# A change to a kernel

A Trainium2 kernel in Tile for eight cores. Each change is traced through the code before it is run; then its result is given, and at the end why.

## The inputs

From the reference program:

~~~python
kernel_name = 'mk_conv_seq_d1_conv_nchw256_8f67ee'
_drawn_inputs = setup_float32
def setup_float32(seed: int = 0):
    np.random.seed(seed)
    _w = jnp.asarray
    def _rec_inputs():
        import jax
        import jax.numpy as jnp
        _gk = jax.random.key(0)
        x = 7.22e-05 + 1 * jax.random.normal(jax.random.fold_in(_gk, 1), (32, 256, 32, 32), jnp.float32)
        return x
    x = _rec_inputs()
    def _L0_conv_setup():
        import jax, jax.numpy as jnp
        import numpy as np
        GROUPS = 8
        EPS = 1e-05
        def _group_norm(x, w, b):
            B, C, H, W = x.shape
            xr = x.reshape(B, GROUPS, C // GROUPS, H, W)
            mean = xr.mean(axis=(2, 3, 4), keepdims=True)
            var = xr.var(axis=(2, 3, 4), keepdims=True)
            h = (xr - mean) * jax.lax.rsqrt(var + EPS)
            h = h.reshape(B, C, H, W)
            return h * w[None, :, None, None] + b[None, :, None, None]
        key = jax.random.key(0)
        ks = jax.random.split(key, 4)
        B, C, H, W = (32, 256, 32, 32)
        x = jax.random.normal(ks[0], (B, C, H, W), dtype=jnp.float32)
        norm_w = jnp.ones((C,), dtype=jnp.float32)
        norm_b = jnp.zeros((C,), dtype=jnp.float32)
        qkv_w = jax.random.normal(ks[1], (3 * C, C), dtype=jnp.float32) * (1.0 / np.sqrt(C))
        qkv_b = jnp.zeros((3 * C,), dtype=jnp.float32)
        proj_w = jax.random.normal(ks[2], (C, C), dtype=jnp.float32) * (1.0 / np.sqrt(C))
        proj_b = jnp.zeros((C,), dtype=jnp.float32)
        return {'x': x, 'norm_w': norm_w, 'norm_b': norm_b, 'qkv_w': qkv_w, 'qkv_b': qkv_b, 'proj_w': proj_w, 'proj_b': proj_b}
    _L0_conv_all = _L0_conv_setup()
    _L0_conv_in = {k: v for k, v in _L0_conv_all.items() if k in ('norm_w', 'norm_b', 'qkv_w', 'qkv_b', 'proj_w', 'proj_b', )}
    del _L0_conv_all
    return {
        "x": x,
        "L0_conv_norm_w": _L0_conv_in["norm_w"],
        "L0_conv_norm_b": _L0_conv_in["norm_b"],
        "L0_conv_qkv_w": _L0_conv_in["qkv_w"],
        "L0_conv_qkv_b": _L0_conv_in["qkv_b"],
        "L0_conv_proj_w": _L0_conv_in["proj_w"],
        "L0_conv_proj_b": _L0_conv_in["proj_b"],
    }
def setup_float32(seed=0):
    import zlib
    import numpy as np
    out = dict(_drawn_inputs(seed))
    spreads = {'L0_conv_norm_w': (1.0, 0.2),
     'L0_conv_norm_b': (0.0, 0.1),
     'L0_conv_qkv_b': (0.0, 0.1),
     'L0_conv_proj_b': (0.0, 0.1)}
    factors = {}
    for name, (base, spread) in spreads.items():
        noise = np.random.default_rng([zlib.crc32(name.encode()), seed]).standard_normal(out[name].shape)
        drawn = base * np.exp(spread * noise) if base else spread * noise
        out[name] = jnp.asarray(drawn.astype(out[name].dtype))
    for name, factor in factors.items():
        out[name] = (out[name] * factor).astype(out[name].dtype)
    return out
def setup_inputs():
    return {k: jnp.asarray(v).astype(jnp.bfloat16) for k, v in setup_float32(0).items()}
~~~

## The kernel

This version passes the check below.

~~~python
import itertools
from concourse import mybir
from concourse import bass
from concourse.libnrt import PhysicalAddress, get_dma_mask_from_physical, logical_to_physical_core_id
from concourse.masks import make_identity
BF = mybir.dt.bfloat16
F32 = mybir.dt.float32
ALU = mybir.AluOpType
ACTF = mybir.ActivationFunctionType
ENG = mybir.EngineType
NB = 4
BLOCKS = [(b, q, 512) for b in range(NB - 1) for q in (0, 512)][:-1]
BLOCKS += [(NB - 2, q, 256) for q in (512, 768)]
BLOCKS += [(NB - 1, q, 256) for q in range(0, 1024, 256)]
NCH = len(BLOCKS)
WHOLE = 4
OWN_SEM = NCH - 2
CHUNKS = [c for n in range(NCH) for c in ([(n, (0, 1))] if n < WHOLE else [(n, (0,)), (n, (1,))])]
LN_SAFE = 40.0
def input_shard_spec():
    return {}
def target_of(arm):
    rank = arm.logical % 8
    pa = PhysicalAddress.from_phys(
        logical_to_physical_core_id(arm.logical - rank, arm.node_id_4), node_id=arm.node_id_4
    )
    return rank, pa
def kernel(tc, ins, outs):
    nc = tc.nc
    x = ins["x"].rearrange("b c h w -> b c (h w)")
    out = outs[0].rearrange("b c h w -> b c (h w)")
    with (
        tc.sbuf_pool(name="big", bufs=1) as big,
        tc.sbuf_pool(name="work", bufs=2) as work,
        tc.psum_pool(name="ps", bufs=2) as ps,
        tc.manual_schedule(engines={ENG.PE, ENG.Activation, ENG.DVE, ENG.Pool, ENG.SP}),
    ):
        land = [big.tile([128, 7, 2, nq] if n < WHOLE else [128, 2, 7, nq], BF, name=f"land{n}") for n, (_, _, nq) in enumerate(BLOCKS[:-1])]
        nq = BLOCKS[-1][2]
        tail0 = big.tile([128, 7, nq], BF, name="tail0")
        tail1 = big.tile([128, 7, nq + NCH], BF, name="tail1")
        final = big.tile([128, 2 * nq + NCH], BF, name="final")
        flags = tail1[:, :, nq:]
        mine = final[:, 2 * nq:]
        xt = [big.tile([128, 2, 1024], BF, name=f"xt{b}") for b in range(NB)]
        wqkv = big.tile([128, 6, 256], BF, name="wqkv")
        wp = big.tile([128, 2, 256], BF, name="wp")
        vrow = big.tile([14, 128], BF, name="vrow")
        nc.scalar.preload_act_table_set("natural_log_exp_and_others")
        for arm in tc.SwitchCoreId([ENG.SP, ENG.Activation], n=128):
            src = x[arm.logical % 8 * NB].rearrange("(h p) n -> p h n", p=128)
            nc.sync.dma_start(out=xt[0][:, 0:1], in_=src[:, 0:1])
            for i in range(2):
                nc.scalar.dma_start(out=xt[0][:, 1:2, i * 512:(i + 1) * 512], in_=src[:, 1:2, i * 512:(i + 1) * 512])
        def load_vec(eng, r0, name):
            src = ins[name].rearrange("(t p) -> t p", p=128)
            eng.dma_start(out=vrow[r0:r0 + src.shape[0], :], in_=src)
        w_src = ins["L0_conv_qkv_w"].rearrange("(t p) c -> p t c", p=128)
        load_vec(nc.sync, 0, "L0_conv_norm_w")
        nc.sync.dma_start(out=wqkv[:, 0:4], in_=w_src[:, 0:4])
        nc.sync.dma_start(out=wqkv[:, 4:6], in_=w_src[:, 4:6])
        nc.sync.dma_start(out=wp[:], in_=ins["L0_conv_proj_w"].rearrange("(t p) c -> p t c", p=128))
        warm = big.tile([128, 256], BF, name="warm")
        nc.vector.memset(warm[:], 0.0)
        ident = big.tile([128, 128], BF, name="ident")
        make_identity(nc, ident[:])
        load_vec(nc.gpsimd, 2, "L0_conv_norm_b")
        load_vec(nc.gpsimd, 4, "L0_conv_qkv_b")
        load_vec(nc.gpsimd, 10, "L0_conv_proj_b")
        G = big.tile([128, 128], F32, name="G")
        nc.vector.memset(G[:], 0.0)
        for g in range(4):
            eng = nc.vector if g < 2 else nc.gpsimd
            eng.memset(G[32 * g:32 * g + 32, 32 * g:32 * g + 32], 1.0 / 32)
        ones = big.tile([128, 128], BF, name="ones")
        nc.gpsimd.memset(ones[:], 1.0)
        spare = work.tile([128, 8, 512], BF, name="P", tag="P")
        junk = spare[:, 0:2, :].rearrange("p a n -> p (a n)")
        nc.gpsimd.memset(flags, 0.0)
        def mm_tile(dt=F32, n=512):
            return ps.tile([128, n], dt, name="mm", tag="mm", bufs=4)
        def sp_tile(dt=F32, n=2 * 512):
            return ps.tile([128, n], dt, name="sp", tag="sp", bufs=2)
        wps = sp_tile(F32, 512)
        def warm_up(k):
            for _ in range(2 * k):
                nc.tensor.matmul(wps[:, 0:256], lhsT=warm[:, 0:128], rhs=warm[:, 0:256], start=True, stop=True)
        warm_up(9)
        M32 = big.tile([128, 2, 256], F32, name="M32")
        Mbf = big.tile([128, 2, 256], BF, name="Mbf")
        W32 = big.tile([128, 2, 256], F32, name="W32")
        Wbf = big.tile([128, 2, 256], BF, name="Wbf")
        wpT = big.tile([128, 2, 256], BF, name="wpT")
        vec = big.tile([128, 12], F32, name="vec")
        vecb = big.tile([128, 12], BF, name="vecb")
        cst = big.tile([128, 4], F32, name="cst")
        vt = [big.tile([128, 8, 256], BF, name=f"vt{i}") for i in range(2)]
        state = [dict() for _ in range(NB)]
        late = []
        def flush():
            todo = sorted(late, key=lambda t: t[0])
            late.clear()
            for _, f in todo:
                f()
        def moments(bs):
            mv = work.tile([128, 2, len(bs), 2], F32, name="mv", tag=f"mv{len(bs)}", bufs=1)
            for i, b in enumerate(bs):
                state[b].update(mv=mv[:, :, i, :], all=mv)
        def stats_dve(b, h):
            s = state[b]
            st = work.tile([128, 2, 6], F32, name="st", tag="st")
            for i in range(2):
                nc.vector.bn_stats(st[:, i, :], xt[b][:, h, i * 512:(i + 1) * 512])
            nc.vector.bn_aggr(s["mv"][:, :, h], st[:].rearrange("p a s -> p (a s)"))
            mean, square = s["mv"][:, 0, h:h + 1], s["mv"][:, 1, h:h + 1]
            nc.vector.scalar_tensor_tensor(square, mean, mean, square, op0=ALU.mult, op1=ALU.add)
        def stats_act(b, h):
            s = state[b]
            nc.scalar.activation(junk, xt[b][:, h, :], ACTF.Identity, scale=1.0 / 1024,
                                 accum_out=s["mv"][:, 0, h:h + 1])
            nc.scalar.activation(junk, xt[b][:, h, :], ACTF.Square, scale=1.0 / 32,
                                 accum_out=s["mv"][:, 1, h:h + 1])
        Gbf = big.tile([128, 128], BF, name="Gbf")
        def split(bs):
            m = 4 * len(bs)
            state[bs[0]]["terms"] = terms = work.tile([128, 3, m], BF, name="terms", tag=f"terms{m}", bufs=1)
            rest = state[bs[0]]["all"][:].rearrange("p s b h -> p (s b h)")
            for i in range(3):
                nc.gpsimd.tensor_copy(terms[:, i, :], rest)
                if i < 2:
                    left = work.tile([128, m], F32, name="left", tag=f"left{m}")
                    nc.gpsimd.tensor_tensor(left[:], rest, terms[:, i, :], op=ALU.subtract)
                    rest = left[:]
        def group(bs, first=None, meanwhile=None):
            m = 2 * len(bs)
            gps = mm_tile(F32, 2 * m)
            if len(bs) > 1:
                for i in range(3):
                    nc.tensor.matmul(gps[:], lhsT=Gbf[:], rhs=state[bs[0]]["terms"][:, i, :], start=(i == 0), stop=(i == 2))
            else:
                nc.tensor.matmul(gps[:], lhsT=G[:], rhs=state[bs[0]]["all"][:].rearrange("p s b h -> p (s b h)"),
                                 start=True, stop=True)
            if first:
                first()
            v2, r, a, gm = (work.tile([128, m], F32, name=k, tag=f"{k}{m}") for k in ("v2", "r", "a", "gm"))
            mb = work.tile([128, m], BF, name="mb", tag=f"mb{m}")
            nc.vector.tensor_copy(gm[:], gps[:, 0:m])
            nc.vector.tensor_mul(v2[:], gm[:], gm[:])
            nc.vector.scalar_tensor_tensor(v2[:], gps[:, m:2 * m], 1e-5, v2[:], op0=ALU.add, op1=ALU.subtract)
            nc.scalar.activation(v2[:], v2[:], ACTF.Ln)
            nc.scalar.activation(r[:], v2[:], ACTF.Exp, scale=-0.5)
            nc.gpsimd.tensor_copy(mb[:], gm[:])
            if meanwhile:
                meanwhile()
            for i, b in enumerate(bs):
                hs = slice(2 * i, 2 * i + 2)
                nc.gpsimd.tensor_tensor(a[:, hs], r[:, hs], vec[:, 0:2], op=ALU.mult)
                state[b].update(r=r[:, hs], a=a[:, hs], mb=mb[:, hs])
        def scale_one(b, key, src, urgent=False):
            s = state[b]
            s[key] = dst = work.tile([128, 2, 256], BF, name=key, tag=key)
            for h in range(2):
                if urgent:
                    nc.vector.tensor_scalar(dst[:, h, :], src[:, h, :], s["r"][:, h:h + 1], vec[:, h:h + 1],
                                            op0=ALU.mult, op1=ALU.mult)
                else:
                    eng = nc.vector if key == "Mb" else nc.gpsimd
                    eng.tensor_scalar_mul(dst[:, h, :], src[:, h, :], s["a"][:, h:h + 1])
        def offset(b, key, w, k):
            s = state[b]
            ups = mm_tile(F32, 2)
            for h in range(2):
                for c in range(2):
                    nc.tensor.matmul(ups[:, h:h + 1], lhsT=s[w][:, c, h * 128:(h + 1) * 128],
                                     rhs=s["mb"][:, c:c + 1], start=(c == 0), stop=(c == 1))
            s[key] = u = work.tile([128, 2], F32, name=key, tag=key, bufs=3)
            nc.vector.tensor_sub(u[:], cst[:, 2 * k:2 * k + 2], ups[:])
            if k == 0:
                nc.vector.tensor_mul(u[:], u[:], s["a"])
        def proj_t(b, q, h):
            s = state[b]
            if "t" not in s:
                s["t"] = work.tile([128, 2, 1024], BF, name="t", tag="t")
            p = mm_tile()
            for c in range(2):
                nc.tensor.matmul(p[:], lhsT=s["Mb"][:, c, h * 128:(h + 1) * 128],
                                 rhs=xt[b][:, c, q * 512:(q + 1) * 512], start=(c == 0), stop=(c == 1))
            return p
        def evac_t(b, q, h, p):
            s = state[b]
            dst = s["t"][:, h, q * 512:(q + 1) * 512]
            if h:
                nc.vector.tensor_scalar(dst, p[:], s["a"][:, h:h + 1], s["ut"][:, h:h + 1],
                                        op0=ALU.mult, op1=ALU.add)
            else:
                nc.scalar.activation(dst, p[:], ACTF.Identity, scale=s["a"][:, h:h + 1], bias=s["ut"][:, h:h + 1])
        def proj_v(b, j):
            s = state[b]
            p = mm_tile()
            for jj in range(2):
                for c in range(2):
                    nc.tensor.matmul(p[:, jj * 256:(jj + 1) * 256],
                                     lhsT=xt[b][:, c, (2 * j + jj) * 128:(2 * j + jj + 1) * 128],
                                     rhs=s["Wb"][:, c, :], start=(c == 0), stop=(c == 1))
            dst = vt[b % 2][:, 2 * j:2 * j + 2, :]
            copy = nc.vector.tensor_copy if j % 2 else nc.scalar.copy
            late.append((0, lambda: copy(dst, p[:].rearrange("p (j n) -> p j n", j=2))))
        blk = [dict() for _ in range(NCH)]
        def scores(n):
            b, q0, nq = BLOCKS[n]
            s = state[b]
            P = work.tile([128, 8, nq], BF, name="P", tag="P")
            A = work.tile([128, 2, nq], BF, name="A", tag="A")
            D = work.tile([128, nq], BF, name="D", tag="D")
            blk[n].update(P=P, D=D)
            def add(k):
                if k == 1:
                    nc.vector.tensor_add(A[:], P[:, 0:2, :], P[:, 2:4, :])
                else:
                    nc.vector.tensor_add(A[:], A[:], P[:, 2 * k:2 * k + 2, :])
            def fold():
                nc.vector.tensor_add(D[:], A[:, 0, :], A[:, 1, :])
            g = 1024 // nq
            for k in range(8 // g):
                sp = sp_tile()
                for jj in range(g):
                    j = g * k + jj
                    for c in range(2):
                        nc.tensor.matmul(sp[:, jj * nq:(jj + 1) * nq], lhsT=xt[b][:, c, j * 128:(j + 1) * 128],
                                         rhs=s["t"][:, c, q0:q0 + nq], start=(c == 0), stop=(c == 1))
                flush()
                nc.scalar.activation(P[:, g * k:g * k + g, :], sp[:].rearrange("p (j n) -> p j n", j=g),
                                     ACTF.Exp, scale=1.0 / 16)
                for m in range(g * k // 2, g * (k + 1) // 2):
                    if m and (n < NCH - 1 or m == 1):
                        late.append((1.2 if m == 3 else 1, lambda m=m: add(m)))
                        if m == (1 if n == NCH - 1 else 3):
                            late.append((1.4, fold))
                yield
        def attend(n, cc):
            b, q0, nq = BLOCKS[n]
            P, D = blk[n]["P"], blk[n]["D"]
            last = n == NCH - 1
            if last:
                og = [final[:, 0:nq], final[:, nq:2 * nq]]
            else:
                og = work.tile([128, 2, nq], BF, name="og" if n < OWN_SEM else f"og{n}", tag="og" if n < OWN_SEM else f"og{n}",
                               bufs=3 if n < OWN_SEM else 1)
                blk[n]["og"] = og
                og = [og[:, 0, :], og[:, 1, :]]
            rz = work.tile([128, 512], F32, name="rz", tag="rz")
            def invert(zb):
                ln = work.tile([128, 512], F32, name="ln", tag="ln")
                nc.scalar.activation(ln[:, 0:nq], zb[:, 0:nq], ACTF.Ln)
                nc.scalar.activation(rz[:, 0:nq], ln[:, 0:nq], ACTF.Exp, scale=-1.0)
                late.append((1 if last else 3, lambda: nc.vector.tensor_reduce(
                    mine[:, n:n + 1], ln[:, 0:nq], axis=mybir.AxisListType.X, op=ALU.max, apply_absolute_value=True)))
            if n >= OWN_SEM:
                first = 0 if last else 1
                xu = big.tile([128, 2 - first, nq], F32, name=f"xu{n}")
                for h in range(first, 2):
                    nc.gpsimd.tensor_scalar(xu[:, h - first, :], xt[b][:, h, q0:q0 + nq], state[b]["uo"][:, h:h + 1], None, op0=ALU.add)
            def finish(h, p):
                o = work.tile([128, 512], F32, name="o", tag="o")
                if last or (h and n >= OWN_SEM):
                    cuts = [slice(q, q + nq // 2) for q in (0, nq // 2)]
                    parts = p
                    for c, part in zip(cuts, parts):
                        nc.vector.tensor_mul(o[:, c], part, rz[:, c])
                    for c in cuts:
                        nc.vector.tensor_tensor(og[h][:, c], o[:, c], xu[:, h - first, c], op=ALU.add)
                    ship(n, (h,), cc)
                    return
                nc.vector.tensor_mul(o[:, 0:nq], p[:, 0:nq], rz[:, 0:nq])
                def complete():
                    nc.vector.scalar_tensor_tensor(og[h], o[:, 0:nq], state[b]["uo"][:, h:h + 1],
                                                   xt[b][:, h, q0:q0 + nq], op0=ALU.add, op1=ALU.add)
                    hs = next(hs for m, hs in CHUNKS if m == n and h in hs)
                    if h == hs[-1]:
                        ship(n, hs, cc)
                return complete
            def finish_between():
                done = []
                at = (1.3, 1.5) if n == NCH - 3 else (2, 2)
                late.append((at[0], lambda: done.append(finish(1, p))))
                late.append((at[1], lambda: done[0]()))
            def row_sums():
                zb = mm_tile()
                parts = [D[:], *(P[:, j, :] for j in range(4, 8))] if last else [D[:]]
                for i, part in enumerate(parts):
                    nc.tensor.matmul(zb[:, 0:nq], lhsT=ones[:], rhs=part, start=(i == 0), stop=(i == len(parts) - 1))
                late.append((0, lambda: invert(zb)))
            def by_halves(h):
                half = nq // 2
                ends = [mm_tile(F32, half) for _ in range(2)]
                for i, p in enumerate(ends):
                    for j in range(8):
                        nc.tensor.matmul(p[:], lhsT=vt[b % 2][:, j, h * 128:(h + 1) * 128],
                                         rhs=P[:, j, i * half:(i + 1) * half], start=(j == 0), stop=(j == 7))
                    if i:
                        late.append((2, lambda: finish(h, [p[:] for p in ends])))
                    yield
            if last:
                row_sums()
            for h in range(2):
                if last or (h and n >= OWN_SEM):
                    yield from by_halves(h)
                    continue
                p = mm_tile()
                for jq in range(2):
                    for j in range(4 * jq, 4 * jq + 4):
                        nc.tensor.matmul(p[:, 0:nq], lhsT=vt[b % 2][:, j, h * 128:(h + 1) * 128], rhs=P[:, j, :],
                                         start=(j == 0), stop=(j == 7))
                        if (n, h, j) == (NCH - 2, 0, 5):
                            row_sums()
                    if h == 0 and jq == 1:
                        if n < NCH - 2:
                            row_sums()
                        late.append((2, lambda p=p: (finish(0, p) or (lambda: None))()))
                    elif h == jq == 1:
                        finish_between()
                    yield
        owed = []
        def ship(n, hs, cc):
            b, q0, nq = BLOCKS[n]
            k = CHUNKS.index((n, hs))
            h0, h1 = hs[0], hs[-1] + 1
            last = n == NCH - 1
            if last:
                src, dst = ((final[:, 0:nq], tail0[:]), (final[:, nq:], tail1[:]))[h0]
                own, lands = final[:, 0:2 * nq].rearrange("p (h n) -> p h n", h=2), [dst[:, :, 0:nq]]
            else:
                og = blk[n]["og"]
                src, dst = (og[:], land[n][:]) if n < WHOLE else (og[:, h0, :], land[n][:, h0])
                own = og[:]
                lands = [land[n][:, :, h] if n < WHOLE else land[n][:, h] for h in hs]
            if h1 == 2:
                nc.sync.dma_start(out=out[b, :, q0:q0 + nq].rearrange("(h p) n -> p h n", p=128), in_=own)
            out_r = out.rearrange("(r b) (h p) n -> b h p r n", b=NB, p=128)
            def store(eng, r0, r1):
                for h, t in zip(hs, lands):
                    eng.dma_start(out=out_r[b, h, :, r0:r1, q0:q0 + nq], in_=t[:, r0 - 1:r1 - 1])
            split, end = n >= NCH - 2, (n, hs) == CHUNKS[-1]
            parts = [(1, 4, cc.sems[k]), (4, 8, cc.sems[k + 4])] if split else [(1, 8, cc.sems[k])]
            def expect(arm, r0, r1, sem):
                tot = 0
                for r in range(r0, r1):
                    peer = logical_to_physical_core_id(arm.logical + r, arm.node_id_4)
                    tot += get_dma_mask_from_physical(peer, arm.pa.phys).bit_count()
                cc.wait_inc(sem, tot, acquire=[dst[:, r0 - 1:r1 - 1]])
            if split and (last or h0):
                owed.append((nc.scalar, expect, store, *parts[0]))
            if last or not split:
                owed.append((nc.sync, expect, store, *parts[-1]))
            if last and not end:
                engines = [ENG.Pool]
            else:
                engines = [ENG.Pool, ENG.SP, ENG.Activation] if end else [ENG.Pool, ENG.SP]
            for arm in tc.SwitchCoreId(engines, n=128):
                rank, pa = target_of(arm)
                if rank:
                    mask = get_dma_mask_from_physical(arm.pa.phys, pa.phys)
                    done = cc.sems[len(CHUNKS) + 4 + (mask.bit_count() == 16)] if n >= OWN_SEM else None
                    sem = next(sem for r0, r1, sem in parts if r0 <= rank < r1)
                    cc.remote_dma(dst[:, rank - 1], src, remote_sem=sem, pid=pa.pnc, routing_id=pa.rid,
                                  dma_engine_mask=mask, local_sem=done)
                    if done is not None:
                        cc.wait_inc(done, mask.bit_count(), acquire_for_writing=[src], block_collective=end)
                else:
                    if n == 0:
                        cc.wait_entry_barrier(synchronizes=[*(t[:] for t in land), tail0[:], tail1[:]])
                    if split and not last:
                        for part in parts[h0:]:
                            expect(arm, *part)
                            store(nc.sync, *part[:2])
                    elif end or not last:
                        for eng, wait, put, r0, r1, sem in owed:
                            wait(arm, r0, r1, sem)
                            put(eng, r0, r1)
            if end or not split:
                owed.clear()
        def run(*streams):
            todo = [[0, k, g] for k, g in streams]
            first = todo[0]
            while todo:
                st = min(todo, key=lambda t: (t[0] + (0.1 if t is first else 0.5)) / t[1])
                st[0] += 1
                if next(st[2], "end") == "end" or st[0] == st[1]:
                    for _ in st[2]:
                        pass
                    todo.remove(st)
        with tc.collective(replica_groups=[list(range(8))], shared_outs=[*(t[:] for t in land), tail0[:], tail1[:]], sems=len(CHUNKS) + 6) as cc:
            moments([0])
            stats_act(0, 0)
            stats_dve(0, 1)
            for b in range(1, NB):
                nc.vector.memset(xt[b][:, 0:2, 0:1], 0.0)
            for arm in tc.SwitchCoreId([ENG.SP], n=128):
                for b in range(1, NB):
                    nc.sync.dma_start(out=xt[b][:], in_=x[arm.logical % 8 * NB + b].rearrange("(h p) n -> p h n", p=128))
            mps = [mm_tile(F32, 256), sp_tile(F32, 256)]
            def product(h, o):
                nc.tensor.matmul(mps[h][:], lhsT=wqkv[:, o, h * 128:(h + 1) * 128], rhs=wqkv[:, 2 + o, :],
                                 start=(o == 0), stop=(o == 1))
            tps = mm_tile(BF)
            product(1, 0)
            product(1, 1)
            vps = mm_tile(BF, 16)
            nc.tensor.transpose(vps[:, 0:12], vrow[0:12, :], ident[0:12, 0:12])
            nc.vector.tensor_copy(vec[:], vps[:, 0:12])
            nc.scalar.activation(W32[:, 1, :], mps[1][:], ACTF.Copy, scale=vec[:, 1:2])
            def other_half():
                product(0, 0)
                product(0, 1)
                for o in range(2):
                    for t in range(2):
                        nc.tensor.transpose(tps[:, o * 256 + t * 128:o * 256 + (t + 1) * 128],
                                            wp[:, t, o * 128:(o + 1) * 128], ident[:])
                nc.scalar.copy(M32[:, 0, :], mps[0][:])
            def cast():
                nc.vector.tensor_copy(wpT[:], tps[:].rearrange("p (h n) -> p h n", h=2))
                nc.gpsimd.tensor_copy(vecb[:], vec[:])
                nc.vector.tensor_copy(Mbf[:, 1, :], mps[1][:])
                nc.gpsimd.tensor_copy(Mbf[:, 0, :], M32[:, 0, :])
            group([0], other_half, cast)
            warm_up(3)
            gw = mm_tile()
            for h in range(2):
                for o in range(2):
                    nc.tensor.matmul(gw[:, h * 256:(h + 1) * 256], lhsT=wqkv[:, 4 + o, h * 128:(h + 1) * 128],
                                     rhs=wpT[:, o, :], start=(o == 0), stop=(o == 1))
            cps = mm_tile(F32, 2)
            for h in range(2):
                hs = slice(h * 128, (h + 1) * 128)
                for o in range(2):
                    nc.tensor.matmul(cps[:, h:h + 1], lhsT=wqkv[:, 2 + o, hs], rhs=vecb[:, 4 + o:5 + o],
                                     start=(o == 0), stop=False)
                for c in range(2):
                    nc.tensor.matmul(cps[:, h:h + 1], lhsT=Mbf[:, c, hs], rhs=vecb[:, 2 + c:3 + c],
                                     start=False, stop=(c == 1))
            s = state[0]
            s["Mb"] = work.tile([128, 2, 256], BF, name="Mb", tag="Mb")
            nc.vector.tensor_scalar(s["Mb"][:, 0, :], M32[:, 0, :], s["r"][:, 0:1], vec[:, 0:1], op0=ALU.mult, op1=ALU.mult)
            nc.scalar.activation(s["Mb"][:, 1, :], W32[:, 1, :], ACTF.Copy, scale=s["r"][:, 1:2])
            nc.vector.tensor_copy(cst[:, 0:2], cps[:])
            nc.scalar.copy(W32[:], gw[:].rearrange("p (h n) -> p h n", h=2))
            offset(0, "ut", "Mb", 0)
            p00 = proj_t(0, 0, 0)
            p01 = proj_t(0, 0, 1)
            evac_t(0, 0, 0, p00)
            nc.scalar.copy(M32[:, 1, :], mps[1][:])
            evac_t(0, 0, 1, p01)
            p10 = proj_t(0, 1, 0)
            p11 = proj_t(0, 1, 1)
            evac_t(0, 1, 0, p10)
            scale_one(0, "Wb", W32, True)
            evac_t(0, 1, 1, p11)
            nc.gpsimd.tensor_copy(Wbf[:], W32[:])
            nc.gpsimd.tensor_copy(Gbf[:], G[:])
            def const_v():
                cps = mm_tile(F32, 2)
                for h in range(2):
                    hs = slice(h * 128, (h + 1) * 128)
                    for o in range(2):
                        nc.tensor.matmul(cps[:, h:h + 1], lhsT=wpT[:, o, hs], rhs=vecb[:, 8 + o:9 + o],
                                         start=(o == 0), stop=False)
                    for c in range(2):
                        nc.tensor.matmul(cps[:, h:h + 1], lhsT=Wbf[:, c, hs], rhs=vecb[:, 2 + c:3 + c],
                                         start=False, stop=(c == 1))
                nc.vector.tensor_add(cst[:, 2:4], cps[:], vec[:, 10:12])
                offset(0, "uo", "Wb", 1)
                yield
            def stats(b, bs):
                if b == bs[0]:
                    moments(bs)
                for h in range(2):
                    stats_dve(b, h)
                    if h and b == bs[-1] and len(bs) > 1:
                        split(bs)
                    yield
            def pause():
                yield
            def groups(bs):
                group(bs)
                yield
            def scales(b):
                scale_one(b, "Mb", M32)
                scale_one(b, "Wb", W32)
                yield
            def make_t(b):
                for q in range(2):
                    for h in range(2):
                        if q + h == 0:
                            p = proj_t(b, 0, 0)
                            offset(b, "ut", "Mb", 0)
                        else:
                            p = proj_t(b, q, h)
                        late.append((0, lambda q=q, h=h, p=p: evac_t(b, q, h, p)))
                        yield
            def make_v(b):
                for j in range(4):
                    proj_v(b, j)
                    if b and j == 1:
                        offset(b, "uo", "Wb", 1)
                    yield
            def s_len(n):
                return 8 * BLOCKS[n][2] // 1024
            for n in range(NCH):
                b, q0, nq = BLOCKS[n]
                if n == 2:
                    flush()
                streams = [(s_len(n), scores(n))]
                if n:
                    streams.append((4, attend(n - 1, cc)))
                if n == 0:
                    streams.append((5, itertools.chain(make_v(0), const_v())))
                    streams.append((3, itertools.chain(pause(), stats(1, [1]))))
                elif n == 1:
                    streams.append((8, itertools.chain(pause(), groups([1]), pause(), scales(1), make_t(1))))
                    streams.append((2, stats(2, [2, 3])))
                elif q0 == 0:
                    if b < NB - 1:
                        streams.append((4, make_v(b)))
                    else:
                        streams.append((2, vs))
                    if n == 2:
                        streams.append((5, itertools.chain(stats(3, [2, 3]), pause(), pause(), groups([2, 3]))))
                    elif b + 1 < NB:
                        streams.append((1, scales(b + 1)))
                elif q0 >= 512 and b + 1 < NB:
                    if q0 == 512:
                        ts = make_t(b + 1)
                    if n == 3:
                        streams.append((6, itertools.chain(scales(2), pause(), ts)))
                        run(*streams)
                        continue
                    streams.append((nq // 128, itertools.islice(ts, nq // 128)))
                    if q0 > 512:
                        vs = make_v(b + 1)
                        streams.append((2, itertools.islice(vs, 2)))
                run(*streams)
            for _ in attend(NCH - 1, cc):
                flush()
            top = big.tile([128, 2], F32, name="top")
            safe = big.tile([128, 1], mybir.dt.int32, name="safe")
            nc.vector.tensor_reduce(top[:, 0:1], flags, axis=mybir.AxisListType.XY, op=ALU.max)
            nc.vector.tensor_reduce(top[:, 1:2], mine, axis=mybir.AxisListType.X, op=ALU.max)
            nc.vector.tensor_scalar(safe[:], top[:, 0:1], top[:, 1:2], LN_SAFE, op0=ALU.max, op1=ALU.is_le)
        def redo(b):
            xf = xt[0]
            nc.sync.dma_start(out=xf[:], in_=x[bass.ds(b, 1)].rearrange("o (h p) n -> p (o h) n", p=128))
            k = 0
            s = state[0] = dict()
            moments([k])
            for h in range(2):
                stats_dve(k, h)
            group([k])
            scale_one(k, "Mb", M32)
            scale_one(k, "Wb", W32)
            offset(k, "ut", "Mb", 0)
            offset(k, "uo", "Wb", 1)
            for q in range(2):
                for h in range(2):
                    evac_t(k, q, h, proj_t(k, q, h))
            for j in range(4):
                proj_v(k, j)
                flush()
            with tc.For_i(0, 1024, 128) as q0:
                qs = bass.ds(q0, 128)
                sp = sp_tile()
                for g in range(2):
                    for c in range(2):
                        nc.tensor.matmul(sp[:, g * 512:(g + 1) * 512], lhsT=s["t"][:, c, qs],
                                         rhs=xf[:, c, g * 512:(g + 1) * 512], start=(c == 0), stop=(c == 1))
                m = work.tile([128, 1], F32, name="m", tag="m")
                z = work.tile([128, 1], F32, name="z", tag="z")
                nc.vector.tensor_reduce(m[:], sp[:], axis=mybir.AxisListType.X, op=ALU.max)
                nc.vector.tensor_scalar_mul(m[:], m[:], -1.0 / 16)
                both = work.tile([128, 8, 512], BF, name="P", tag="P")
                P = both[:, 0:2, :].rearrange("p a n -> p (a n)")
                PT = both[:, 2:4, :].rearrange("p a n -> p (a n)")
                nc.scalar.activation(P, sp[:], ACTF.Exp, scale=1.0 / 16, bias=m[:], accum_out=z[:])
                nc.vector.reciprocal(z[:], z[:])
                nc.vector.tensor_scalar_mul(P, P, z[:])
                pp = sp_tile(BF, 1024)
                for j in range(8):
                    nc.tensor.transpose(pp[:, j * 128:(j + 1) * 128], P[:, j * 128:(j + 1) * 128], ident[:])
                nc.scalar.copy(PT, pp[:])
                og = work.tile([128, 2, 128], BF, name="og", tag="og", bufs=3)
                for h in range(2):
                    av = mm_tile()
                    for j in range(8):
                        nc.tensor.matmul(av[:, 0:128], lhsT=vt[k % 2][:, j, h * 128:(h + 1) * 128],
                                         rhs=PT[:, j * 128:(j + 1) * 128], start=(j == 0), stop=(j == 7))
                    nc.vector.scalar_tensor_tensor(og[:, h, :], av[:, 0:128], s["uo"][:, h:h + 1], xf[:, h, qs],
                                                   op0=ALU.add, op1=ALU.add)
                nc.sync.dma_start(out=out[bass.ds(b, 1), :, qs].rearrange("o (h p) n -> p (o h) n", p=128), in_=og[:])
        ok = nc.values_load(safe[0:1, 0:1], min_val=0, max_val=1)
        with tc.If(ok == 0, preferred_fallthrough_block=False):
            with tc.For_i(0, NB * 8, 1) as b:
                redo(b)
~~~

## The check

Each version is built for the chip and then run in the instruction-level simulator with its race detector on. The run must end, and the outputs must be finite and agree with the reference within bounds. A version can fail by a data race, a semaphore race, a deadlock, NaN or inf, wrong values, a read of memory that it has not written, or a refusal by the build. The simulator fills memory that was never written with NaN and refuses most reads of bytes that still belong to an earlier tile. Tile gives a tile its slot at its first write; tiles of one tag take their slots in the order in which the code first writes them, while other ready work may be reordered; a deadlock over slots is found when the kernel is built.

## Change 1, to the kernel above

~~~diff
--- before.py
+++ after.py
@@ -1,6 +1,7 @@
 import itertools
 from concourse import mybir
 from concourse import bass
+from concourse.bass_isa import ReduceOp
 from concourse.libnrt import PhysicalAddress, get_dma_mask_from_physical, logical_to_physical_core_id
 from concourse.masks import make_identity
 BF = mybir.dt.bfloat16
@@ -285,6 +286,11 @@
                 late.append((at[0], lambda: done.append(finish(1, p))))
                 late.append((at[1], lambda: done[0]()))
             def row_sums():
+                if n < NCH - 2:
+                    zs = rz
+                    nc.gpsimd.partition_all_reduce(zs[:, 0:nq], D[:], 128, ReduceOp.add)
+                    late.append((0, lambda: invert(zs)))
+                    return
                 zb = mm_tile()
                 parts = [D[:], *(P[:, j, :] for j in range(4, 8))] if last else [D[:]]
                 for i, part in enumerate(parts):
~~~

### Trace

1. Hunk 1 imports `ReduceOp` from `concourse.bass_isa`. Hunk 2 puts a branch in `row_sums` for `n < NCH - 2`: `zs = rz` (tag "rz", F32 [128,512], `bufs=2`), a Pool `partition_all_reduce` from `D` (tag "D", BF16 [128,nq]) into `zs[:, 0:nq]`, and a late `invert(zs)`. The `zb` PSUM tile (tag "mm") and its ones-matmul vanish for those blocks.

2. Which blocks? `BLOCKS` has 6-1=5 entries of 512, two of 256 in image 2, then four of 256 in image 3: NCH=11. Blocks 0 to 8 branch: 0 to 4 with nq=512, 5 to 8 with nq=256. Block 9 reaches `row_sums` at `(n, h, j) == (NCH - 2, 0, 5)` and block 10 uses `if last`; both keep the matmul. Every slice lies within rz's 512 columns.

3. Is the sum the same quantity? Before, `lhsT=ones` of 128x128 gave every output partition the sum of D over 128 partitions in fp32. An all-reduce with add over 128 channels gives each partition that same column sum. D already folds eight key blocks through A: P pairs 0 to 3, then A[0]+A[1]. The output is F32. The input stays BF16, as before.

4. Are the operands legal on Pool? The Trainium skill's PSUM page denies Pool any PSUM access. `rz` comes from `work.tile` and `D` too; both are SBUF, so the evacuation question does not arise. The GPSIMD page names cross-partition reduction as this engine's work. Whether the builder accepts BF16 in with F32 out for this call, or needs a Q7 library beside `remote_dma`, the Trainium skill does not say; this stays a residual risk.

5. Is D written before the Pool read in code order? At the last trip of `scores(n)`, `fold` is queued at 1.4. `run` for block n+1 picks scores first: its key is 0.1/4=0.025 or 0.1/2=0.05, against 0.5/4=0.125 for attend and 0.0625 for the 8-step stream. That first scores step calls `flush()`, so add(3) at 1.2 and fold precede attend's second step, where `row_sums` runs. For n+1=2 an earlier `flush()` does it. The DVE write to Pool read is a tracked tile dependency.

6. Who writes rz first now? Previously it was the ACT Exp; now the Pool reduce. Then `invert(zs)`: Ln reads `zb[:, 0:nq]`, which is rz, into `ln`; Exp reads ln and overwrites rz. Does Exp destroy sums still needed? The only other reader of the log sum is `tensor_reduce`, and it takes `ln`, not rz. Exp depends on Ln through ln, so the overwrite follows the read. The closure's parameter is the same tile, and `zs` is local per call.

7. Do the multiplies see the reciprocal? `invert` is queued at 0, finish(0) at 2 in the same attend step, and finish(1) at 2 (or 1.3 for n=8) later. The sorted flush emits Pool, Ln, Exp, then `tensor_mul`, so DVE takes rz after Exp.

8. Slots: rz(2) reuses a slot of rz(0). Its last reader, finish(1) of block 0, flushes in the first step of scores(2), while the Pool write for block 2 comes during scores(3). D(2)'s fold is flushed in scores(3), while D(0)'s Pool read was emitted during scores(1). Both releases precede the claims. At block 8, rz and D follow the same distance; blocks 9 and 10 claim after their predecessors' readers were emitted. Tag "mm" merely loses one claimant per block among four slots.

9. Can Pool's in-order queue close a cycle? Before reduce(n) stand gains, `tensor_scalar_mul`, and remote sends of earlier blocks. Those sends wait on og from DVE work emitted earlier. The first send waits on the entry barrier in `ship(0)`, flushed during scores(2); reduce(0) and reduce(1)'s predecessors need no later peer data. Waits on `done` begin only at n >= 9, after all nine reduces. Every wait points backwards in the code. A slow reduce delays, without blocking forever.

10. Does the Q7 core warning apply? The preceding Pool instructions do not write D; DVE does, under a semaphore. The next Pool user of rz is another reduce after slot release. The removed matmul read D, not P: P's readers, DVE's adds in `add(k)` and the attention matmuls, are unchanged and tracked separately.

11. Weighing: the riskiest new access is Pool's write of rz ahead of the in-place Ln/Exp; the chain through `ln` and the late keys 0 and 2 order it. What stays open is the builder's acceptance of the mixed dtypes and the library. The printed lines point to a pass.

Verdict before the run: it passes the check (chance of passing: 71 in 100).

### Result

The version passed the check.

## Why change 1 passed

A near version read memory that it had not written, or went out of bounds:

~~~text
concourse.bass_interp.WorkerFailure: Worker process crashed during simulation: 1 (exit code 1), 2 (exit code 1), 3 (exit code 1), 4 (exit code 1), 5 (exit code 1), 6 (exit code 1), 7 (exit code 1), 8 (exit code 1)
Worker 1 raised RuntimeError: Attempt to read data for psum tensor mm_1183 (id: 28) accessed memory that's potentially conflicting with
- mm_1063 (line 81, id: 15)
~~~

From that version to this one:

~~~diff
--- before.py
+++ after.py
@@ -2,4 +2,5 @@
 from concourse import mybir
 from concourse import bass
+from concourse.bass_isa import ReduceOp
 from concourse.libnrt import PhysicalAddress, get_dma_mask_from_physical, logical_to_physical_core_id
 from concourse.masks import make_identity
@@ -286,11 +287,11 @@
                 late.append((at[1], lambda: done[0]()))
             def row_sums():
+                if n < NCH - 2:
+                    zs = rz
+                    nc.gpsimd.partition_all_reduce(zs[:, 0:nq], D[:], 128, ReduceOp.add)
+                    late.append((0, lambda: invert(zs)))
+                    return
                 zb = mm_tile()
                 parts = [D[:], *(P[:, j, :] for j in range(4, 8))] if last else [D[:]]
-                if len(parts) == 1:
-                    w = nq // 2
-                    for i in range(2):
-                        nc.tensor.matmul(zb[64 * i:64 * i + 64, 0:w], lhsT=ones[:, 0:64], rhs=D[:, i * w:(i + 1) * w], start=True, stop=True)
-                    parts = []
                 for i, part in enumerate(parts):
                     nc.tensor.matmul(zb[:, 0:nq], lhsT=ones[:], rhs=part, start=(i == 0), stop=(i == len(parts) - 1))
~~~

The place most easily broken is the hand-over from the row sum to `invert`, which reads all 128 partitions of `zb[:, 0:nq]`. In this version `nc.gpsimd.partition_all_reduce(zs[:, 0:nq], D[:], 128, ReduceOp.add)` writes exactly that region of `rz` for blocks 0 to 8. Blocks 9 and 10 keep matmuls that write `zb[:, 0:nq]`. The in-place reuse holds because Ln moves the sums into `ln` before Exp overwrites `rz`, and the late key 0 of `invert`, below the 2 of the first head's multiply queued in the same attend step, puts that multiply after it; the second head's multiply is queued in attend's fourth step, after a flush has emitted `invert`. Both `D` and `rz` are SBUF, as Pool needs.

The near version packed two halves by partition: `zb[64 * i:64 * i + 64, 0:w]` with `w = nq // 2`. For nq=512 only columns 0 to 255 were written, while `activation(ln[:, 0:nq], zb[:, 0:nq], ACTF.Ln)` still read 0 to 511. Columns 256 to 511 still belonged to an earlier tile of tag "mm", hence `mm_1183` against `mm_1063`. The reader is likely Ln on block 0's row sum; the message names tiles, not the instruction.

The deciding rule comes from the checker's message: for most reads, a tile may be read only where its own bytes were written. On a chip the near version would likely have taken the logarithm of whatever an earlier tile left in those columns (not run).

The trace in hindsight. The forecast was right. Steps 3 and 6 decided it: same sum on every partition, full-width write, `ln` between Ln and the overwrite. Step 8 is false in "flushes in the first step of scores(2)": block 0's finish(1) is queued in attend's fourth step (key 3.5/4, after scores' last at 3.1/4), so the explicit `flush()` under `if n == 2` emits it before scores(2) starts. Step 9 repeats this in "flushed during scores(2)"; the same call emits `ship(0)`. Both orders still hold. Step 7 is false in "The sorted flush emits Pool": `row_sums` calls `partition_all_reduce` directly, so the reduce is emitted in the attend step itself, before the flush that emits Ln, Exp and the first head's multiply; its conclusion stands. The pass settles step 4's doubt, BF16 in and F32 out, for the builder and simulator; Pool's behaviour on a chip is not run.

To carry over. When a PSUM row sum is repacked or moved to another engine, compare the partitions and columns its producer writes with those its consumer reads, and check that an in-place consumer saves the value before overwriting it.
